# A change to a kernel

A Trainium2 kernel in raw Bass. Each change is traced through the code before it is run; then its result is given, and at the end why.

## The inputs

From the reference program:

~~~python
kernel_name = 'mk_macaron_d1_jaxref_r4_a65c74'
~~~

The reference program's inputs, by name, type and shape:

~~~text
L0_attn_x: float32 [8, 1024, 256]
L0_attn_gamma_h: float32 [256]
L0_attn_wq_h: float32 [256, 512]
L0_attn_wkv_h: float32 [256, 1024]
L0_attn_wo_h: float32 [512, 256]
L0_attn_ln_g: float32 [256]
L0_attn_ln_b: float32 [256]
L0_attn_wqkv_l: float32 [256, 1536]
L0_attn_wo_l: float32 [512, 256]
L0_attn_rt_q: float32 [256]
L0_attn_rt_kv: float32 [256]
L0_ffn_router_w: float32 [256, 8]
L0_ffn_router_b: float32 [8]
L0_ffn_W1: float32 [8, 256, 128]
L0_ffn_b1: float32 [8, 128]
L0_ffn_W2: float32 [8, 128, 256]
L0_ffn_b2: float32 [8, 256]
~~~

## The kernel

This version passes the check below. Parts that the changes do not touch are left out, as marked.

~~~python
from contextlib import ExitStack
import numpy as np
import concourse.bass as bass
from concourse import mybir
F32 = mybir.dt.float32
F32R = mybir.dt.float32r
BF16 = mybir.dt.bfloat16
U8 = mybir.dt.uint8
I32 = mybir.dt.int32
ALU = mybir.AluOpType
ACT = mybir.ActivationFunctionType
AX_X = mybir.AxisListType.X
P = 128
WIN = 64
KEYS = 4 * WIN
HALO = WIN
NSEL = 256
HEADS, DH = 8, 64
HP = HEADS // 2
# ... lines 20 to 22 left out
A_SLOTS, B_SLOTS = 8, 32
SLOTS = A_SLOTS + B_SLOTS
def build(nc, x_in, gamma_h, wq_h, wkv_h, wo_h, ln_g, ln_b, wqkv, wo_l, rt_q, rt_kv,
          router_w, router_b, w1, b1, w2, b2, out):
    pe, act, dve, pool, sp = nc.tensor, nc.scalar, nc.vector, nc.gpsimd, nc.sync
    ROWS, N, D = x_in.shape
    E, _, FF = w1.shape
    T = N // P
    C = D // P
    INNER = HEADS * DH
    HC = INNER // P
    TG = T // 2
    NG = TG * P
    ST = NSEL // P
# ... lines 37 to 43 stand in the diff
        def sem(name):
            return ctx.enter_context(nc.semaphore(name))
        base = -(-nc.sbuf_base // 64) * 64
        top = [base]
# ... lines 48 to 55 left out
        def sb(name, shape, dt=F32):
            name_of_last[0] = name
            size = int(np.prod(shape[1:])) * {BF16: 2, U8: 1}.get(dt, 4)
            return at(name, shape, dt, room(size))
        wqkv_s = [sb("wqkv_hi", [P, C, 3 * INNER], F32R), sb("wqkv_lo", [P, C, 3 * INNER], F32R)]
        wqh_s = sb("wqh", [P, C, INNER])
        wkvh_s = sb("wkvh", [P, C, 2 * INNER])
        wol_s = sb("wol", [P, HC, D])
        woh_s = sb("woh", [P, HC, D])
# ... lines 65 to 71 left out
        ident = sb("ident", [P, P])
# ... lines 73 to 76 left out
        mask = sb("mask", [P, 3, KEYS], BF16)
# ... lines 78 to 87 left out
        lrank = sb("lrank", [P, TG, E])
        l2nd = sb("l2nd", [P, TG, E])
        wt = sb("wt", [P, 2, TG])
        place_1 = sb("place_1", [P, TG, E])
# ... lines 92 to 99 stand in the diff
        xt = (at("xt_hi", [P, C, PADDED], F32R, xt_off), at("xt_lo", [P, C, PADDED], F32R, xt_off + C * PADDED * 4))
        seg = [xt_off + HALO * 4 + n * PADDED * 4 for n in range(4)]
        onehot = [[at(f"onehot{r}{h}", [P, TG, NSEL], F32R, seg[2 * r + h]) for h in range(2)] for r in range(2)]
        yr_off = room(2 * T * D * 4)
# ... lines 104 to 106 left out
        srow_off = room(2 * N * 4)
        srow = at("srow", [P, 2, N], F32, srow_off)
        z_row = at("z_row", [P, T, D], F32, srow_off)
        wst_off = x1_off
        n1, n2, n3, n4 = C * E * FF, E * D, C * 3 * INNER, C * E
        w1_st = at("w1_st", [P, C, E, FF], F32, yr_off)
        w2_st = at("w2_st", [P, E, D], F32, yr_off + n1 * 4)
        wqkv_st = at("wqkv_st", [P, C, 3 * INNER], F32, x1_off)
        rw_st = at("rw_st", [P, C, E], F32, y_off)
        b2_st = at("b2_st", [E, D], F32, y_off + 1024)
        iota_i = at("iota_i", [P, NSEL + ST], I32, y_off + 2048)
        z2 = top[0]
        qT = sb("qT", [P, HC, N])
        kT = sb("kT", [P, HC, PADDED])
# ... lines 121 to 127 stand in the diff
        rank_row = at("rank_row", [P, N], F32, hin_off)
        hq = sb("hq", [P, HC, NSEL])
        hk = sb("hk", [P, HC, NSEL])
        hv_off = room(ST * INNER * 4)
        hv = at("hv", [P, ST, INNER], F32, hv_off)
        junk = at("junk", [P, 2, N], U8, hv_off)
        sjunk = at("sjunk", [P, 2, D], U8, hv_off + 2 * N)
# ... lines 135 to 156 left out
        bank = [ctx.enter_context(nc.psum_tensor(f"bank{i}", [P, 512], F32)) for i in range(8)]
        def view(i, pattern, **kw):
            return bank[i][:, :].rearrange(pattern, **kw)
        s_const, s_small, s_late, s_wld = sem("const"), sem("small_ld"), sem("late_ld"), [sem(f"w_ld{i}") for i in range(5)]
        s_whi, s_wlo, s_wst, s_wback = sem("w_hi"), sem("w_lo"), sem("w_stored"), sem("w_back")
        s_gz = sem("gT_zero")
        s_ld = [sem(f"x_ld{i}") for i in range(3)]
        s_st = [sem(f"x_st{i}") for i in range(3)]
        s_rt, s_ex, s_gTh, s_gT = sem("route"), sem("exp2"), sem("gT_hi"), sem("gT_all")
        s_h, s_ge, s_hl, s_o, s_acc, s_ba = sem("hidden"), sem("gelu"), sem("h_lo"), sem("expert"), sem("acc"), sem("bias_acc")
        s_xhi, s_xlo = sem("xt_hi"), sem("xt_lo")
        s_bn = [sem(f"bn{i}") for i in range(3)]
        s_mv = [sem(f"mv_ready{i}") for i in range(3)]
        s_var = [sem(f"var{i}") for i in range(3)]
        s_rs = [sem(f"rs_ready{i}") for i in range(3)]
        s_rstd = [sem(f"rstd{i}") for i in range(3)]
        s_norm = [sem(f"normed{i}") for i in range(3)]
        s_full = sem("job_full")
        s_qkv, s_srow, s_rr, s_hin, s_hp = sem("qkv_left"), sem("srow_left"), sem("rank_row_left"), sem("hin"), sem("hp_left")
        s_ald = [sem(f"a_ld{i}") for i in range(2)]
        s_ast = [sem(f"a_st{i}") for i in range(2)]
# ... lines 178 to 184 stand in the diff
            own = [("gt", k, 0)] if s == 2 else [("bias", k, s - 6)] if s in (6, 7) else []
            return own + nxt
        def ffn_first(k):
            return [("T", k, 0), ("T", k, 1), ("lg", k, 0)]
        def items_of(b, a):
            if a < A_SLOTS:
                return (40 * (b - 1) + 32 + a, 10 * (b - 1) + 8 + a // HP, a % HP) if b > 0 else None
            return (40 * b + a - A_SLOTS, 10 * b + (a - A_SLOTS) // HP, (a - A_SLOTS) % HP) if b < ROWS else None
        def slots():
            for b in range(ROWS + 1):
                for a in range(SLOTS if b < ROWS else A_SLOTS):
                    yield b, a, 40 * (b - 1) + 32 + a
            for a in range(A_SLOTS, A_SLOTS + 12):
                yield ROWS, a, 40 * (ROWS - 1) + 32 + a
        def attn_jobs(b, a, j):
            jobs = []
            if a < A_SLOTS and b < ROWS:
                jobs += [("qkv", b, i) for i in range(3 * a, 3 * a + (4 if a == 7 else 3))]
            if a in (2, 3) and b > 0:
                jobs += [("rr", b - 1, a - 2)]
            s = a - A_SLOTS
            if 0 <= s < 4 and b < ROWS:
                jobs += [("srow", b, s)]
            if 6 <= s < 10 and b > 0:
                jobs += [("sc", b - 1, s - 6)]
            if b < ROWS:
                if s in (25, 26):
                    jobs += [("ga", b, s - 25)]
                if 27 <= s < 32:
# ... lines 214 to 223 stand in the diff
                return None, None
            b, i = divmod(j, 40)
            return 10 * b + i // HP, i % HP
        def heavy_tile(n):
            return n % 10 >= T
        def row_jobs0():
            return [("zt", 0, i) for i in range(4)]
        job_no = {}
        for k in range(GROUPS):
            for job in (ffn_first(0) if k == 0 else []):
                job_no[job] = len(job_no)
            for s in range(10):
                for job in ffn_jobs(k, s, GROUPS - 1):
                    job_no[job] = len(job_no)
        for job in row_jobs0():
            job_no[job] = len(job_no)
        for b_, a_, j_ in slots():
            for job in attn_jobs(b_, a_, j_):
                job_no[job] = len(job_no)
        for k in range(GROUPS, 2 * GROUPS):
            for job in (ffn_first(GROUPS) if k == GROUPS else []):
                job_no[job] = len(job_no)
# ... lines 246 to 248 left out
        def jbank(job):
            return 6 + job_no[job] % 2
        job_in_order = list(job_no)
        def left(job):
# ... lines 253 to 259 left out
            if kind == "bias":
# ... lines 261 to 269 left out
            if kind == "ga":
                return s_hin, 2 * x + i + 1
            if kind == "hp":
# ... lines 273 to 280 stand in the diff
        TILES = 10 * ROWS
        def light_before(n):
            return n // 10 * T + min(n % 10, T)
# ... lines 284 to 297 left out
        def sp_program():
# ... lines 299 to 335 left out
            for b in range(ROWS):
                sp.wait_ge(s_x2, T * (b + 1))
# ... lines 338 to 341 left out
                if b == ROWS - 2:
                    sp.wait_ge(s_pv, 40 * (ROWS - 1) + 32)
# ... lines 344 to 352 left out
            for i in range(2):
                sp.wait_ge(s_ast[i], 16 * (ROWS // 2))
# ... lines 355 to 368 left out
        def pe_program():
# ... lines 370 to 373 left out
            def claim(job):
                if job_no[job] >= 2:
                    pe.wait_ge(*left(job_in_order[job_no[job] - 2]))
                return jbank(job)
            def ffn_turn(k, pr):
                pe.wait_ge(s_norm[0], 2 * k + pr + 1)
                tb = claim(("T", k, pr))
# ... lines 381 to 384 left out
                ins.then_inc(s_full)
            def ffn_logits(k):
                pe.wait_ge(s_xlo, 2 * k + 2)
                tb = claim(("lg", k, 0))
# ... lines 389 to 395 left out
                ins.then_inc(s_full)
            def ffn_gates(k):
                pe.wait_ge(s_rt, NR * (k + 1))
                tb = claim(("gt", k, 0))
                for j in range(TG):
                    ins = pe.transpose(bank[tb][0:E, j * P:(j + 1) * P], gate[:, k % 2, j, :], ident[:, :])
                ins.then_inc(s_full)
            def ffn_bias(k, pr):
                pe.wait_ge(s_gT, k + 1)
                tb = claim(("bias", k, pr))
                for j in range(2):
                    ins = pe.matmul(bank[tb][:, j * D:(j + 1) * D], gT[:, 2 * pr + j, :], b2_s[:, :], start=True, stop=True)
                ins.then_inc(s_full)
            def ffn_group(k, last):
                cols = HALO + (k % 2) * NG
                for s in range(10):
# ... lines 412 to 421 left out
                    if s >= 2:
                        i = E * k + s - 2
                        pe.wait_ge(s_hl, i + 1)
                        for pr in range(2):
                            ob = 2 + 2 * (i % 2) + pr
# ... lines 427 to 442 left out
            def z_turn(b, i):
                pe.wait_ge(s_norm[2], 4 * b + i + 1)
                tb = claim(("zt", b, i))
# ... lines 446 to 449 left out
                ins.then_inc(s_full)
            def project(b, i):
# ... lines 452 to 455 left out
                tb = claim(("qkv", b, i))
                for c in range(C):
                    if i < 16:
                        g, kind, ch = i // 8, i // 4 % 2, i % 4
# ... lines 460 to 466 left out
                ins.then_inc(s_full)
            def score_rows(b, i):
                r, h = i // 2, i % 2
                pe.wait_ge(s_dot, 2 * T * (b + 1))
                tb = claim(("srow", b, i))
                for j in range(4):
                    ins = pe.transpose(bank[tb][:, j * P:(j + 1) * P], scol[:, r, 4 * h + j:4 * h + j + 1].broadcast_to([P, P]), ident[:, :])
                ins.then_inc(s_full)
            def rank_rows(b, h):
                pe.wait_ge(s_rk, NRK * (b + 1))
                tb = claim(("rr", b, h))
                for j in range(4):
                    ins = pe.transpose(bank[tb][:, j * P:(j + 1) * P], rank[:, 0, 4 * h + j:4 * h + j + 1].broadcast_to([P, P]), ident[:, :])
                ins.then_inc(s_full)
            def gather(b, r):
                pe.wait_ge(s_oh, 2 * b + r + 1)
                pe.wait_ge(s_ylo, T * (b + 1))
                tb = claim(("ga", b, r))
# ... lines 485 to 489 left out
                ins.then_inc(s_full)
            def heavy_project(b, i):
# ... lines 492 to 495 left out
                tb = claim(("hp", b, i))
                if i < 4:
                    w = wqh_s if r == 0 else wkvh_s
                    for j in range(2):
                        ch = 2 * (i % 2) + j
                        for c in range(C):
                            ins = pe.matmul(bank[tb][:, j * NSEL:(j + 1) * NSEL], w[:, c, ch * P:(ch + 1) * P], hin[r][:, c, :],
                                            start=(c == 0), stop=(c == C - 1))
                else:
                    for c in range(C):
                        ins = pe.matmul(bank[tb][:, :], hin[1][:, c, (i - 4) * P:(i - 3) * P], wkvh_s[:, c, INNER:2 * INNER],
                                        start=(c == 0), stop=(c == C - 1))
                ins.then_inc(s_full)
            def scatter(b, pr):
                pe.wait_ge(s_rh, 4 * b + pr + 1)
                pe.wait_ge(s_hol, ST * (b + 1))
                tb = claim(("sc", b, pr))
                for j in range(2):
                    for kk in range(ST):
                        for n in range(2):
# ... lines 516 to 523 stand in the diff
                if t < T:
                    if t == 0 and hp == 0:
                        pe.wait_ge(*left(("qkv", b, 24)))
                        pe.wait_ge(*left(("qkv", b, 23)))
                        if b == 0:
                            pe.wait_ge(s_halo, 2)
# ... lines 530 to 575 stand in the diff
                pe.wait_ge(s_oT, n + 1)
                tb = claim(("op", n, 0))
                w = woh_s if heavy_tile(n) else wol_s
                for ch in range(HC):
                    ins = pe.matmul(bank[tb][:, 0:D], oT_s[:, ch, :], w[:, ch, :], start=(ch == 0), stop=(ch == HC - 1))
                ins.then_inc(s_full)
            def job(kind, x, i):
                if kind == "qkv":
                    project(x, i)
                elif kind == "srow":
                    score_rows(x, i)
                elif kind == "rr":
                    rank_rows(x, i)
                elif kind == "ga":
                    gather(x, i)
                elif kind == "hp":
                    heavy_project(x, i)
                elif kind == "sc":
# ... lines 594 to 601 stand in the diff
            pe.wait_ge(s_wlo, 1)
            for pr in range(2):
                ffn_turn(0, pr)
            ffn_logits(0)
            pe.wait_ge(s_wlo, 6)
            for k in range(GROUPS):
                ffn_group(k, GROUPS - 1)
            for i in range(4):
                z_turn(0, i)
            for b, a, j in slots():
# ... lines 612 to 627 stand in the diff
                ffn_turn(GROUPS, pr)
            ffn_logits(GROUPS)
            pe.wait_ge(s_wback, 16 * 5)
            for k in range(GROUPS, 2 * GROUPS):
                ffn_group(k, 2 * GROUPS - 1)
        def act_program():
            def split(dst, src, ld, zero=False):
                act.wait_ge(*ld)
                act.activation(dst, src, ACT.Copy).then_inc(s_whi)
            def ffn_norm(k):
                act.wait_ge(s_rstd[0], k + 1)
                act.wait_ge(s_ld[k % 3], 16 * (k // 3 + 1))
                for q in range(TG):
                    if q % 2 == 0 and k != 0 and k != GROUPS:
                        act.wait_ge(s_full, job_no["T", k - 1, q // 2] + 1)
                    ins = act.activation(y_t[:, q, :], xb[k % 3][:, q, :], ACT.Identity, bias=stat[0]["nm"][:, q:q + 1], scale=stat[0]["rs"][:, q:q + 1])
                    if q % 2:
                        ins.then_inc(s_norm[0])
            def ffn_hi(k, pr):
                job = ("T", k, pr)
                act.wait_ge(s_full, job_no[job] + 1)
# ... lines 649 to 651 left out
                act.activation(xt[0][:, :, col:col + 2 * P], view(jbank(job), "p (c n) -> p c n", c=C), ACT.Copy).then_inc(s_xhi)
            def ffn_gates(k):
                job = ("gt", k, 0)
                act.wait_ge(s_full, job_no[job] + 1)
                if k % GROUPS > 0:
                    act.wait_ge(s_full, job_no["bias", k - 1, 1] + 1)
                gp = view(jbank(job), "p (t n) -> p t n", t=TG)[0:E]
                act.activation(gT[0:E, :, :], gp, ACT.Copy)
                act.activation(gT[64:64 + E, :, :], gp, ACT.Copy).then_inc(s_gTh)
            def ffn_gelu(i):
# ... lines 662 to 665 left out
                act.activation(hh[i % NH][:, :], bank[i % 2][:, :], ACT.Gelu, bias=b1_s[:, i % E:i % E + 1]).then_inc(s_ge)
# ... lines 667 to 677 left out
            def attn_y(p):
# ... lines 679 to 684 left out
                for q in range(TG):
                    ins = act.activation(y_row[:, g * TG + q, :], x1[b % 2][:, g * TG + q, :], ACT.Identity,
                                         bias=stat[1]["nm"][:, q:q + 1], scale=stat[1]["rs"][:, q:q + 1])
                ins.then_inc(s_norm[1])
            def attn_z(p):
# ... lines 690 to 694 left out
                for q in range(TG):
                    ins = act.activation(z_row[:, g * TG + q, :], y_row[:, g * TG + q, :], ACT.Identity,
                                         bias=stat[2]["nm"][:, q:q + 1], scale=stat[2]["rs"][:, q:q + 1])
                    if q % 2:
                        ins.then_inc(s_norm[2])
            def attn_yr(b, t):
                if t == 0:
                    act.wait_ge(s_dot, 2 * T * (b + 1))
                    act.wait_ge(s_rn, 5 * 2 * (b + 1))
                    if b > 0:
                        act.wait_ge(s_full, job_no["ga", b - 1, 1] + 1)
                act.activation(yr[0][:, t, :], y_row[:, t, :], ACT.Copy, scale=rn[:, t // TG, t % TG:t % TG + 1]).then_inc(s_yhi)
            def evac(kind, x, i):
# ... lines 708 to 710 left out
                act.wait_ge(s_full, job_no[job] + 1)
                pv = bank[jbank(job)]
                if kind == "zt":
# ... lines 714 to 716 left out
                    if x > 0 and i == 0:
                        act.wait_ge(s_full, job_no["ga", x - 1, 1] + 1)
# ... lines 719 to 726 left out
                elif kind == "qkv":
# ... lines 728 to 731 left out
                    if i < 16:
                        g, kk, ch = i // 8, i // 4 % 2, i % 4
# ... lines 734 to 737 left out
                    else:
                        if i == 16 and x > 0:
                            act.wait_ge(s_pv, 40 * x - 8)
                        ins = act.activation(V[:, i - 16, :], pv[:, :], ACT.Copy)
                    ins.then_inc(s_qkv)
                elif kind == "srow":
                    if x > 0 and i == 0:
                        act.wait_ge(s_full, job_no["zt", x, 3] + 1)
                    act.activation(srow[:, i // 2, (i % 2) * 512:(i % 2 + 1) * 512], pv[:, :], ACT.Copy).then_inc(s_srow)
                elif kind == "rr":
                    if i == 0:
                        act.wait_ge(s_full, job_no["hp", x, 5] + 1)
                    act.activation(rank_row[:, i * 512:(i + 1) * 512], pv[:, :], ACT.Copy).then_inc(s_rr)
                elif kind == "ga":
                    if i == 0 and x > 0:
                        act.wait_ge(s_rh, 4 * x)
                    for c in range(C):
                        ins = act.activation(hin[i][:, c, :], pv[:, c * NSEL:(c + 1) * NSEL], ACT.Copy, scale=gam_s[:, c:c + 1])
                    ins.then_inc(s_hin)
                elif kind == "hp":
                    if i < 4:
                        dst = hq if i < 2 else hk
                        act.activation(dst[:, 2 * (i % 2):2 * (i % 2) + 2, :], view(jbank(job), "p (j n) -> p j n", j=2), ACT.Copy,
                                       scale=DH ** -0.5 if i < 2 else 1.0).then_inc(s_hp)
                    else:
# ... lines 763 to 773 stand in the diff
                        act.wait_ge(s_full, job_no["sc", x // 10 - 1, 3] + 1)
# ... lines 775 to 797 stand in the diff
            act.dma_start(gam_s[:, :], gamma_h.rearrange("(c p) -> p c", p=P), allow_slow_non_contiguous=True).then_inc(s_small, 16)
            act.dma_start(lng_s[:, :], ln_g.rearrange("(c p) -> p c", p=P), allow_slow_non_contiguous=True).then_inc(s_small, 16)
            act.dma_start(lnb_s[:, :], ln_b.rearrange("(c p) -> p c", p=P), allow_slow_non_contiguous=True).then_inc(s_small, 16)
            act.dma_start(rt_s[:, 0, :], rt_q.rearrange("(a n) -> a n", a=1).broadcast_to([P, D]), allow_slow_non_contiguous=True).then_inc(s_small, 16)
            act.dma_start(rt_s[:, 1, :], rt_kv.rearrange("(a n) -> a n", a=1).broadcast_to([P, D]), allow_slow_non_contiguous=True).then_inc(s_small, 16)
# ... lines 803 to 810 left out
            for at_ in (0, 32):
                act.activation(b2_s[at_:at_ + E, :], b2_st[:, :], ACT.Copy).then_inc(s_whi)
# ... lines 813 to 821 left out
            for i in range(4):
                evac("zt", 0, i)
            for b, a, j in slots():
# ... lines 825 to 838 stand in the diff
                if b + 1 < ROWS and s in (15, 17):
                    attn_y(2 * (b + 1) + (s - 15) // 2)
                if b + 1 < ROWS and s in (25, 27):
# ... lines 842 to 847 left out
        def dve_program():
            def stats(i, n, tiles):
                if n > 0:
                    dve.wait_ge(s_mv[i], n)
                for j, tile in enumerate(tiles):
# ... lines 853 to 872 left out
            def ffn_route(k):
# ... lines 874 to 876 left out
                dve.wait_ge(s_full, job_no[job] + 1)
                dve.tensor_tensor(lg[:, :, :], lgp[:, :, 0, :], rb_s[:, :].unsqueeze(1).broadcast_to([P, TG, E]), ALU.add).then_inc(s_rt)
                dve.wait_ge(s_rt, n + 1)
                dve.tensor_tensor(lg[:, :, :], lgp[:, :, 1, :], lg[:, :, :], ALU.add).then_inc(s_rt)
                dve.wait_ge(s_rt, n + 2)
                dve.tensor_reduce(lmax[:, :], lg[:, :, :], AX_X, ALU.max).then_inc(s_rt)
# ... lines 883 to 887 left out
                dve.tensor_tensor(cmp_e[:, :, :, :], cmp_e[:, :, :, :], lower_e[:, :, :].unsqueeze(1).broadcast_to([P, TG, E, E]), ALU.mult).then_inc(s_rt)
                dve.wait_ge(s_rt, n + 6)
                dve.tensor_tensor(cmp_g[:, :, :, :], cmp_g[:, :, :, :], cmp_e[:, :, :, :], ALU.add).then_inc(s_rt)
                dve.wait_ge(s_rt, n + 7)
                dve.tensor_reduce(lrank[:, :, :], cmp_g[:, :, :, :], AX_X, ALU.add).then_inc(s_rt)
                dve.wait_ge(s_rt, n + 8)
                dve.scalar_tensor_tensor(out=l2nd[:, :, :], in0=lrank[:, :, :], scalar=1.0, in1=lg[:, :, :], op0=ALU.is_equal, op1=ALU.mult).then_inc(s_rt)
                dve.wait_ge(s_rt, n + 9)
                dve.tensor_reduce(t2nd[:, :], l2nd[:, :, :], AX_X, ALU.add).then_inc(s_rt)
                dve.wait_ge(s_rt, n + 10)
                dve.tensor_tensor(t2nd[:, :], t2nd[:, :], lmax[:, :], ALU.subtract).then_inc(s_rt)
            def ffn_gate(k):
                n = NR * k
                dve.wait_ge(s_ex, k + 1)
                dve.tensor_scalar(wt[:, 0, :], t2nd[:, :], 1.0, 2.0, ALU.add, ALU.mult).then_inc(s_rt)
                dve.wait_ge(s_rt, n + 12)
                dve.reciprocal(wt[:, 0, :], wt[:, 0, :]).then_inc(s_rt)
                dve.wait_ge(s_rt, n + 13)
                dve.tensor_tensor(wt[:, 1, :], t2nd[:, :], wt[:, 0, :], ALU.mult).then_inc(s_rt)
                dve.wait_ge(s_rt, n + 14)
                w_of = [wt[:, i, :].unsqueeze(2).broadcast_to([P, TG, E]) for i in range(2)]
                dve.scalar_tensor_tensor(out=place_1[:, :, :], in0=lrank[:, :, :], scalar=1.0, in1=w_of[1], op0=ALU.is_equal, op1=ALU.mult).then_inc(s_rt)
                g = gate[:, k % 2, :, :]
                dve.scalar_tensor_tensor(out=g, in0=lrank[:, :, :], scalar=0.0, in1=w_of[0], op0=ALU.is_equal, op1=ALU.mult).then_inc(s_rt)
                dve.wait_ge(s_rt, n + 16)
                dve.tensor_tensor(g, g, place_1[:, :, :], ALU.add).then_inc(s_rt)
# ... lines 914 to 918 left out
            def ffn_acc(k, e):
# ... lines 920 to 922 left out
                for t in range(TG):
# ... lines 924 to 930 left out
                    ob = 2 + 2 * (i % 2) + t // 2
                    dve.scalar_tensor_tensor(out=x, in0=bank[ob][:, (t % 2) * D:(t % 2 + 1) * D], scalar=gate[:, k % 2, t, e:e + 1], in1=x,
                                             op0=ALU.mult, op1=ALU.add).then_inc(s_acc)
            def ffn_bias(k, pr):
                job = ("bias", k, pr)
                dve.wait_ge(s_full, job_no[job] + 1)
                dve.wait_ge(s_acc, 4 * (E * k + 4 + pr) + 2 * pr + 2)
                here = xb[k % 3][:, 2 * pr:2 * pr + 2, :]
                dve.tensor_tensor(here, view(jbank(job), "p (t n) -> p t n", t=2), here, ALU.add).then_inc(s_ba)
# ... lines 940 to 957 left out
            def split(dst, src, hi, n):
                dve.wait_ge(s_whi, n)
                dve.tensor_tensor(dst, src, hi.bitcast(F32), ALU.subtract).then_inc(s_wlo)
# ... lines 961 to 968 left out
            def dots(b, t):
                dve.wait_ge(s_norm[1], 2 * b + t // TG + 1)
                if t == 0 and b > 0:
                    dve.wait_ge(s_full, job_no["srow", b - 1, 3] + 1)
                    dve.wait_ge(s_rk, NRK * b)
                if t == 0:
                    dve.wait_ge(s_xll, 4 * b + 4)
                    if b > 1:
                        dve.wait_ge(s_full, job_no["sc", b - 2, 3] + 1)
                for r in range(2):
# ... lines 979 to 981 left out
                    dve.tensor_tensor_reduce(scj[:, :], y_row[:, t, :], rt_s[:, r, :], 1.0, 0.0, ALU.mult, ALU.add, scol[:, r, t:t + 1]).then_inc(s_dot)
            def yr_lo(b, t):
                dve.wait_ge(s_yhi, T * b + t + 1)
                dve.scalar_tensor_tensor(out=yr[1][:, t, :], in0=y_row[:, t, :], scalar=rn[:, t // TG, t % TG:t % TG + 1],
                                         in1=yr[0][:, t, :].bitcast(F32), op0=ALU.mult, op1=ALU.subtract).then_inc(s_ylo)
            def rank_piece(b, i):
                r, t, half = i // 16, i % 16 // 2, i % 2
                n = NRK * b
                if i == 0:
                    for q in (2, 3):
                        dve.wait_ge(*left(("srow", b, q)))
                    if b > 0:
                        dve.wait_ge(s_rk, n)
                        dve.wait_ge(s_pv, 40 * b)
                        dve.wait_ge(s_full, job_no["rr", b - 1, 1] + 1)
# ... lines 997 to 1002 left out
                if half == 0:
# ... lines 1004 to 1007 left out
                    if t > 0:
                        dve.tensor_scalar(jk[:, 0:t * P], srow[:, r, 0:t * P], s, 0.0, ALU.is_gt, ALU.add, accum_out=k4[:, 0:1]).then_inc(s_rk)
                    if t < T - 1:
                        dve.tensor_scalar(jk[:, (t + 1) * P:N], srow[:, r, (t + 1) * P:N], s, 0.0, ALU.is_ge, ALU.add, accum_out=k4[:, 1:2]).then_inc(s_rk)
                else:
                    dve.scalar_tensor_tensor(out=sj[:, 0:P], in0=srow[:, r, d], scalar=s, in1=later[:, :],
                                             op0=ALU.is_ge, op1=ALU.mult, accum_out=k4[:, 2:3]).then_inc(s_rk)
                    dve.scalar_tensor_tensor(out=sj[:, P:2 * P], in0=srow[:, r, d], scalar=s, in1=not_later[:, :],
                                             op0=ALU.is_gt, op1=ALU.mult, accum_out=k4[:, 3:4]).then_inc(s_rk)
                    if t == T - 1:
                        dve.wait_ge(s_rk, rank_count(b, r, t, 1))
                        dve.tensor_reduce(rank[:, r, :], rank4[:, r, :, :], AX_X, ALU.add).then_inc(s_rk)
            def one_hots(b, r):
                dve.wait_ge(s_rk, rank_count(b, r, T - 1, 1) + 1)
                dve.wait_ge(s_full, job_no["qkv", b, 24] + 1)
# ... lines 1023 to 1025 left out
            def rank_hots(b, pr):
                dve.wait_ge(*left(("rr", b, 1)))
                dve.wait_ge(*left(("rr", b, 0)))
                if pr >= 2:
                    dve.wait_ge(s_full, job_no["sc", b, pr - 2] + 1)
                elif b > 0:
                    dve.wait_ge(s_full, job_no["sc", b - 1, pr + 2] + 1)
                if b + 1 < ROWS:
                    dve.wait_ge(s_xll, 4 * (b + 1) + pr % 2 + 3)
                    dve.wait_ge(s_dot, 2 * T * (b + 2))
                for kk in range(ST):
                    ins = dve.tensor_scalar(rank_hot[pr % 2][:, kk, :], rank_row[:, pr * 2 * P:(pr + 1) * 2 * P], iota_col[:, kk:kk + 1], None, ALU.is_equal)
# ... lines 1038 to 1069 stand in the diff
                if kind == "sc":
                    dve.wait_ge(s_full, job_no[job] + 1)
                    dve.wait_ge(s_x2, T * (x + 1))
                    here = x1[x % 2][:, 2 * i:2 * i + 2, :]
                    dve.tensor_tensor(here, view(jbank(job), "p (t n) -> p t n", t=2), here, ALU.add).then_inc(s_sca)
                elif kind == "op" and not heavy_tile(x):
                    b, t = divmod(x, 10)
                    dve.wait_ge(s_full, job_no[job] + 1)
                    dve.tensor_tensor(x1[b % 2][:, t, :], pv[:, 0:D], x1[b % 2][:, t, :], ALU.add).then_inc(s_x2)
                elif kind == "op":
                    b, t = divmod(x, 10)
                    dve.wait_ge(s_hhi, ST * b + t - T + 1)
                    dve.tensor_tensor(ho[1][:, t - T, :], pv[:, 0:D], ho[0][:, t - T, :].bitcast(F32), ALU.subtract).then_inc(s_hol)
# ... lines 1083 to 1102 left out
            for b, a, j in slots():
                s = a - A_SLOTS
                if 0 <= j < 40 * ROWS:
                    maxima(b, a)
                if b < ROWS and s < 0:
# ... lines 1108 to 1116 stand in the diff
                    for i in rank_pieces(s):
                        rank_piece(b, i)
                    if 5 <= s < 13:
# ... lines 1120 to 1122 left out
                if b + 1 < ROWS:
# ... lines 1124 to 1134 left out
        def pool_program():
            def rstd(i, n, after):
                t = stat[i]
                pool.wait_ge(s_mv[i], n + 1)
                if n > 0:
                    pool.wait_ge(s_norm[i], after)
                    pool.wait_ge(s_rstd[i], n)
                pool.tensor_scalar(t["vt"][:, :], t["mv"][:, :, 1], LN_EPS, None, ALU.add).then_inc(s_var[i])
                pool.tensor_scalar(t["nm"][:, :], t["mv"][:, :, 0], -1.0, None, ALU.mult).then_inc(s_var[i])
                pool.wait_ge(s_var[i], 2 * n + 1)
                pool.tensor_tensor(t["rs"][:, :], t["vt"][:, :], minus_half[:, :], ALU.pow).then_inc(s_rs[i])
                pool.wait_ge(s_rs[i], n + 1)
                pool.wait_ge(s_var[i], 2 * n + 2)
                pool.tensor_tensor(t["nm"][:, :], t["nm"][:, :], t["rs"][:, :], ALU.mult).then_inc(s_rstd[i])
            def row_norm(p):
                b, g = divmod(p, 2)
                n, mv = rn[:, g, :], stat[2]["mv"]
                pool.wait_ge(s_mv[2], p + 1)
                if b > 0:
                    pool.wait_ge(s_yhi, T * b)
                    pool.wait_ge(s_ylo, T * b)
                pool.tensor_tensor(n, mv[:, :, 0], mv[:, :, 0], ALU.mult).then_inc(s_rn)
                pool.wait_ge(s_rn, 5 * p + 1)
                pool.tensor_tensor(n, n, mv[:, :, 1], ALU.add).then_inc(s_rn)
                pool.wait_ge(s_rn, 5 * p + 2)
                pool.tensor_scalar(n, n, float(D), NORM_MIN ** 2, ALU.mult, ALU.max).then_inc(s_rn)
                pool.wait_ge(s_rn, 5 * p + 3)
                pool.tensor_tensor(n, n, minus_half[:, :], ALU.pow).then_inc(s_rn)
                pool.wait_ge(s_rn, 5 * p + 4)
                pool.tensor_scalar(n, n, float(D) ** 0.5, None, ALU.mult).then_inc(s_rn)
# ... lines 1165 to 1167 left out
            def ffn_group(k, last):
                for s in range(10):
                    if s == 0 and k < last:
                        rstd(0, k + 1, 2 * k + 2)
# ... lines 1172 to 1175 left out
                    if s == 9 and k < last:
                        exp2nd(k + 1)
            def xl_lo(b, i):
                job = ("zt", b, i)
# ... lines 1180 to 1188 stand in the diff
            pool.memset(ident[:], 0.0).then_inc(s_const)
            pool.memset(later[:], 0.0).then_inc(s_const)
            pool.memset(not_later[:], 1.0).then_inc(s_const)
            pool.memset(lower_e[:], 1.0).then_inc(s_const)
            pool.memset(minus_half, -0.5).then_inc(s_const)
            pool.memset(euler, float(np.e)).then_inc(s_const)
            pool.memset(mask[:], 0.0).then_inc(s_const)
            for part in xt:
                pool.memset(part[:, :, 0:HALO].bitcast(F32), 0.0)
                pool.memset(part[:, :, HALO + N:PADDED].bitcast(F32), 0.0)
# ... lines 1199 to 1203 left out
            pool.affine_select(out=ident[:, :], in_=ident[:, :], compare_op=ALU.not_equal, fill=1.0, base=0, pattern=[[-1, P]], channel_multiplier=1).then_inc(s_const)
# ... lines 1205 to 1208 left out
            pool.memset(mask[0:WIN, :, 3 * WIN:KEYS], MASKED).then_inc(s_const)
            pool.wait_ge(s_const, 18)
            pool.memset(mask[0:WIN, 0, 0:WIN], MASKED).then_inc(s_const)
            pool.wait_ge(s_const, 19)
            pool.memset(mask[WIN:P, :, 0:WIN], MASKED).then_inc(s_const)
            pool.wait_ge(s_const, 20)
            pool.memset(mask[WIN:P, 2, 3 * WIN:KEYS], MASKED).then_inc(s_const)
            pool.wait_ge(s_const, CONST)
            rstd(0, 0, 0)
            exp2nd(0)
            for k in range(GROUPS):
                ffn_group(k, GROUPS - 1)
                if k in (12, 13):
                    rstd(1, k - 12, k - 12)
                if k in (14, 15):
                    rstd(2, k - 14, 2 * (k - 14))
                    row_norm(k - 14)
            for i in range(4):
                xl_lo(0, i)
            pool.wait_ge(s_o, 2 * E * GROUPS)
            pool.wait_ge(s_full, job_no["bias", GROUPS - 1, 1] + 1)
            for i in range(3):
                pool.wait_ge(s_st[i], 16 * ((GROUPS - 1 - i) // 3 + 1))
# ... lines 1232 to 1245 stand in the diff
            exp2nd(GROUPS)
            for k in range(GROUPS, 2 * GROUPS):
                ffn_group(k, 2 * GROUPS - 1)
        pe_program()
# ... lines 1250 to 1271 left out
~~~

## The check

Each version is built for the chip and then run in the instruction-level simulator with its race detector on. The run must end, and the outputs must be finite and agree with the reference within bounds. A version can fail by a data race, a semaphore race, a deadlock, NaN or inf, wrong values, a read of memory that it has not written, or a refusal by the build. The simulator fills memory that was never written with NaN and refuses most reads of bytes that still belong to an earlier tile. The race detector takes semaphore waits and drains, with what follows from them, as order. Queue order serves between TensorE's matmuls and transposes, except in the row-tile case below; on another engine it does not order a compute instruction's write after an earlier compute instruction's read, whatever the distance. It also counts as data races, when nothing orders them, two engines on one PSUM bank and 32-partition quadrant, reads included; two matmuls from different row tiles of one tiling mode into one bank and quadrant; and two Pool instructions in which different Q7 cores both read or both write the same 16 partitions, the cores being counted from each operand's start partition. A wait on an engine's compute instruction covers its earlier compute instructions. Most reads of SBUF or PSUM bytes last written under another tensor's name are refused, padding included.

## Change 1, to the kernel above

~~~diff
--- before.py
+++ after.py
@@ -37,7 +37,8 @@
     PADDED = N + 2 * HALO
     GROUPS = 2 * ROWS
     NH = 3
-    NP = 3
+    NP = 4
+    NS = 3
     assert FF == P and KEYS == NSEL and HC == 4 and TG == 4 and C == 2
     ctx = ExitStack()
     with ctx:
@@ -92,8 +93,8 @@
         t2nd = sb("t2nd", [P, TG])
         gate = sb("gate", [P, 2, TG, E])
         nmax = sb("nmax", [P, 4, 2])
-        den = sb("den", [P, 2, HEADS])
-        rden = sb("rden", [P, HEADS])
+        den = sb("den", [P, 4, 2])
+        rden = sb("rden", [P, 4, 2])
         x1_off = room(2 * T * D * 4)
         x1 = [at(f"x1_{i}", [P, T, D], F32, x1_off + i * T * D * 4) for i in range(2)]
         xt_off = room(2 * C * PADDED * 4)
@@ -121,7 +122,6 @@
         V = sb("V", [P, T + 1, INNER])
         prob = [sb(f"prob{i}", [P, 2, KEYS]) for i in range(NP)]
         probT = [sb(f"probT{i}", [P, 4, P]) for i in range(2)]
-        o_s = sb("o_s", [P, INNER])
         oT_s = sb("oT_s", [P, HC, P])
         hin_off = room(2 * C * NSEL * 4)
         hin = [at(f"hin{r}", [P, C, NSEL], F32, hin_off + r * C * NSEL * 4) for r in range(2)]
@@ -178,7 +178,7 @@
         s_rn, s_xlf, s_xll, s_halo = sem("rn_step"), sem("xl_f"), sem("xl_lo"), sem("halo")
         s_dot, s_yhi, s_ylo = sem("dot"), sem("yr_hi"), sem("yr_lo")
         s_sim, s_nm, s_soft, s_tp, s_pt, s_pv = sem("sim"), sem("nmax_ready"), sem("soft"), sem("probT_p"), sem("probT_s"), sem("pv")
-        s_rden, s_on, s_oT, s_x2, s_hhi, s_hol = sem("rden_ready"), sem("o_normed"), sem("oT_ready"), sem("x2"), sem("ho_hi_ready"), sem("ho_lo_ready")
+        s_rden, s_pn, s_oT, s_x2, s_hhi, s_hol = sem("rden_ready"), sem("prob_normed"), sem("oT_ready"), sem("x2"), sem("ho_hi_ready"), sem("ho_lo_ready")
         s_rk, s_oh, s_rh, s_sca = sem("rank_step"), sem("onehot_ready"), sem("rank_hot_ready"), sem("scatter_add")
         def ffn_jobs(k, s, last):
             nxt = [] if k == last else [("T", k + 1, 0)] if s == 3 else [("T", k + 1, 1)] if s == 4 else [("lg", k + 1, 0)] if s == 8 else []
@@ -214,10 +214,9 @@
                     if s > 27 and b + 1 < ROWS:
                         jobs += [("zt", b + 1, s - 28)]
                     jobs += [("hp", b, i) for i in ((0,), (1,), (2, 3), (4,), (5,))[s - 27]]
-            for back, kind in ((4, "ot"), (5, "op")):
-                n, hp = tile_at(j - back)
-                if n is not None and hp == HP - 1:
-                    jobs += [(kind, n, 0)]
+            n, hp = tile_at(j - 6)
+            if n is not None and hp == HP - 1:
+                jobs += [("op", n, 0)]
             return jobs
         def tile_at(j):
             if not 0 <= j < 40 * ROWS:
@@ -273,8 +272,6 @@
                 return s_hp, 6 * x + i + 1
             if kind == "sc":
                 return s_sca, 4 * x + i + 1
-            if kind == "ot":
-                return s_oT, x + 1
             return (s_hol, ST * (x // 10) + x % 10 - T + 1) if heavy_tile(x) else (s_x2, light_before(x + 1))
         NR = 17
         NRK = 1 + 2 * (4 * T - 2) + 2
@@ -516,8 +513,6 @@
                             ins = pe.matmul(bank[tb][:, j * D:(j + 1) * D], rank_hot[pr % 2][:, kk, j * P:(j + 1) * P], ho[n][:, kk, :],
                                             start=(kk == 0 and n == 0), stop=(kk == ST - 1 and n == 1))
                 ins.then_inc(s_full)
-            def head(hp, h):
-                return hp // 2 * 4 + hp % 2 + 2 * h
             def scores(b, a):
                 j, n, hp = items_of(b, a)
                 t = n % 10
@@ -530,46 +525,40 @@
                 elif t == T and hp == 0:
                     for i in (4, 5):
                         pe.wait_ge(*left(("hp", b - 1, i)))
-                if j >= 2:
-                    if heavy_tile(tile_at(j - 2)[0]):
-                        pe.wait_ge(s_soft, j - 1)
+                for h in range(2):
+                    g = 2 * j + h
+                    if g >= NS:
+                        if heavy_tile(tile_at((g - NS) // 2)[0]):
+                            pe.wait_ge(s_soft, g - NS + 1)
+                        else:
+                            pe.wait_ge(s_nm, g - NS + 1)
+                    hs = slice(h * DH, (h + 1) * DH)
+                    if t < T:
+                        ins = pe.matmul(bank[g % NS][:, 0:KEYS], qT[hs, hp, t * P:(t + 1) * P], kT[hs, hp, t * P:t * P + KEYS], start=True, stop=True)
                     else:
-                        pe.wait_ge(s_nm, j - 1)
-                sv = view(j % 2, "p (h k) -> p h k", h=2)
-                for h in range(2):
-                    hs, ch = slice(hp % 2 * DH, (hp % 2 + 1) * DH), head(hp, h) // 2
-                    if t < T:
-                        ins = pe.matmul(sv[:, h, :], qT[hs, ch, t * P:(t + 1) * P], kT[hs, ch, t * P:t * P + KEYS], start=True, stop=True)
-                    else:
-                        ins = pe.matmul(sv[:, h, :], hq[hs, ch, (t - T) * P:(t - T + 1) * P], hk[hs, ch, :], start=True, stop=True)
-                ins.then_inc(s_sim)
+                        ins = pe.matmul(bank[g % NS][:, 0:KEYS], hq[hs, hp, (t - T) * P:(t - T + 1) * P], hk[hs, hp, :], start=True, stop=True)
+                    ins.then_inc(s_sim)
             def turn(j):
-                pe.wait_ge(s_soft, j + 1)
+                pe.wait_ge(s_pn, j + 1)
                 if j >= 2:
                     pe.wait_ge(s_pt, j - 1)
                 for h in range(2):
                     for kk in range(2):
-                        ins = pe.transpose(bank[2 + j % 2][:, (2 * h + kk) * P:(2 * h + kk + 1) * P], prob[j % NP][:, h, kk * P:(kk + 1) * P], ident[:, :])
+                        ins = pe.transpose(bank[3 + j % 2][:, (2 * h + kk) * P:(2 * h + kk + 1) * P], prob[j % NP][:, h, kk * P:(kk + 1) * P], ident[:, :])
                 ins.then_inc(s_tp)
             def values(j):
                 n, hp = tile_at(j)
-                t, ob = n % 10, 4 + n % 2
+                t = n % 10
                 pe.wait_ge(s_pt, j + 1)
-                if hp == 0 and n >= 2:
-                    pe.wait_ge(s_on, n - 1)
-                for h in range(2):
-                    hd = head(hp, h)
-                    hs = slice(hd * DH, (hd + 1) * DH)
-                    for kk in range(2):
-                        ins = pe.matmul(bank[ob][:, hs], probT[j % 2][:, 2 * h + kk, :], V[:, t + kk, hs] if t < T else hv[:, kk, hs],
-                                        start=(kk == 0), stop=(kk == 1))
+                if hp == 0 and n >= 1:
+                    pe.wait_ge(s_oT, n)
+                for kk in range(2):
+                    for h in range(2):
+                        hd = 2 * hp + h
+                        hs = slice(hd * DH, (hd + 1) * DH)
+                        ins = pe.matmul(bank[5][h * DH:(h + 1) * DH, hp * P:(hp + 1) * P], V[:, t + kk, hs] if t < T else hv[:, kk, hs],
+                                        probT[j % 2][:, 2 * h + kk, :], start=(kk == 0), stop=(kk == 1))
                 ins.then_inc(s_pv)
-            def out_turn(n):
-                pe.wait_ge(s_on, n + 1)
-                tb = claim(("ot", n, 0))
-                for ch in range(HC):
-                    ins = pe.transpose(bank[tb][:, ch * P:(ch + 1) * P], o_s[:, ch * P:(ch + 1) * P], ident[:, :])
-                ins.then_inc(s_full)
             def out_proj(n):
                 if n == 0:
                     pe.wait_ge(s_late, 64)
@@ -594,8 +583,6 @@
                     scatter(x, i)
                 elif kind == "zt":
                     z_turn(x, i)
-                elif kind == "ot":
-                    out_turn(x)
                 else:
                     out_proj(x)
             pe.wait_ge(s_const, CONST)
@@ -612,16 +599,16 @@
                 todo = attn_jobs(b, a, j)
                 for n, what in enumerate(todo[0:1]):
                     job(*what)
-                if 0 <= j - 2 < 40 * ROWS:
-                    turn(j - 2)
+                if 0 <= j - 3 < 40 * ROWS:
+                    turn(j - 3)
                 for n, what in enumerate(todo[1:2]):
                     job(*what)
                 if 0 <= j < 40 * ROWS:
                     scores(b, a)
                 for n, what in enumerate(todo[2:3]):
                     job(*what)
-                if 0 <= j - 3 < 40 * ROWS:
-                    values(j - 3)
+                if 0 <= j - 4 < 40 * ROWS:
+                    values(j - 4)
                 for n, what in enumerate(todo[3:]):
                     job(*what)
             for pr in range(2):
@@ -763,11 +750,6 @@
                         if i == 4:
                             act.wait_ge(s_rk, NRK * (x + 1))
                         act.activation(hv[:, i - 4, :], pv[:, :], ACT.Copy).then_inc(s_hp)
-                elif kind == "ot":
-                    if x >= 1:
-                        act.wait_ge(s_full, job_no["op", x - 1, 0] + 1)
-                    ins = act.activation(oT_s[:, :, :], view(jbank(job), "p (c n) -> p c n", c=HC), ACT.Copy)
-                    ins.then_inc(s_oT)
                 else:
                     n = x % 10 - T
                     if n == 0 and x >= 10:
@@ -775,23 +757,27 @@
                     act.activation(ho[0][:, n, :], pv[:, 0:D], ACT.Copy).then_inc(s_hhi)
             def exps(b, a):
                 j, n, hp = items_of(b, a)
-                act.wait_ge(s_nm, j + 1)
-                if j >= NP:
+                if j >= 4:
+                    act.wait_ge(s_rden, j - 3)
+                light = n % 10 < T
+                if not light:
                     act.wait_ge(s_tp, j - NP + 1)
-                if hp == 0 and n >= 2:
-                    act.wait_ge(s_on, n - 1)
-                light = n % 10 < T
-                src = prob[j % NP] if light else view(j % 2, "p (h k) -> p h k", h=2)
                 for h in range(2):
-                    hd = hp // 2 * 4 + hp % 2 + 2 * h
-                    ins = act.activation(prob[j % NP][:, h, :], src[:, h, :], ACT.Exp, bias=nmax[:, j % 4, h:h + 1], scale=-1.0 if light else 1.0,
-                                         accum_out=den[:, n % 2, hd:hd + 1])
-                ins.then_inc(s_soft)
+                    g = 2 * j + h
+                    act.wait_ge(s_nm, g + 1)
+                    src = prob[j % NP][:, h, :] if light else bank[g % NS][:, 0:KEYS]
+                    act.activation(prob[j % NP][:, h, :], src, ACT.Exp, bias=nmax[:, j % 4, h:h + 1], scale=-1.0 if light else 1.0,
+                                   accum_out=den[:, j % 4, h:h + 1]).then_inc(s_soft)
             def turned(j):
                 act.wait_ge(s_tp, j + 1)
                 if j >= 2:
                     act.wait_ge(s_pv, j - 1)
-                act.activation(probT[j % 2][:, :, :], view(2 + j % 2, "p (a n) -> p a n", a=4), ACT.Copy).then_inc(s_pt)
+                act.activation(probT[j % 2][:, :, :], view(3 + j % 2, "p (a n) -> p a n", a=4), ACT.Copy).then_inc(s_pt)
+            def values_left(n):
+                act.wait_ge(s_pv, 40 * (n // 10) + 4 * (n % 10) + HP)
+                if n >= 1:
+                    act.wait_ge(s_full, job_no["op", n - 1, 0] + 1)
+                act.activation(oT_s[:, :, :], view(5, "p (c n) -> p c n", c=HC), ACT.Copy).then_inc(s_oT)
             act.dma_start(rb_s[:, :], router_b.rearrange("(a n) -> a n", a=1).broadcast_to([P, E]), allow_slow_non_contiguous=True).then_inc(s_small, 16)
             act.dma_start(b1_s[:, :], b1.rearrange("e f -> f e"), allow_slow_non_contiguous=True).then_inc(s_small, 16)
             act.dma_start(b2_st[:, :], b2).then_inc(s_small, 16)
@@ -825,14 +811,17 @@
                 todo = attn_jobs(b, a, j)
                 for what in todo[0:1]:
                     evac(*what)
-                if 0 <= j - 2 < 40 * ROWS:
-                    turned(j - 2)
+                if 0 <= j - 3 < 40 * ROWS:
+                    turned(j - 3)
                 for what in todo[1:2]:
                     evac(*what)
                 if 0 <= j < 40 * ROWS:
                     exps(b, a)
                 for what in todo[2:]:
                     evac(*what)
+                n, hp = tile_at(j - 4)
+                if n is not None and hp == HP - 1:
+                    values_left(n)
                 s = a - A_SLOTS
                 if b < ROWS and 4 <= s < 12:
                     attn_yr(b, s - 4)
@@ -1038,32 +1027,25 @@
                 ins.then_inc(s_rh)
             def maxima(b, a):
                 j, n, hp = items_of(b, a)
-                dve.wait_ge(s_sim, j + 1)
+                t = n % 10
                 if j >= 4:
-                    dve.wait_ge(s_soft, j - 3)
-                sv = view(j % 2, "p (h k) -> p h k", h=2)
-                t = n % 10
-                if t < T:
-                    if j >= NP:
-                        dve.wait_ge(s_tp, j - NP + 1)
-                    which = 0 if t == 0 else 2 if t == T - 1 else 1
-                    for h in range(2):
-                        ins = dve.tensor_tensor_reduce(prob[j % NP][:, h, :], sv[:, h, :], mask[:, which, :], -1.0, 3e38, ALU.add, ALU.min, nmax[:, j % 4, h:h + 1])
-                else:
-                    ins = dve.tensor_reduce(nmax[:, j % 4, :], sv, AX_X, ALU.max, negate=True)
-                ins.then_inc(s_nm)
-            def o_norm(n):
-                j = n // 10 * 40 + n % 10 * HP + HP - 1
-                dve.wait_ge(s_soft, j + 1)
-                if n > 0:
-                    dve.wait_ge(s_on, n)
-                dve.reciprocal(rden[:, :], den[:, n % 2, :]).then_inc(s_rden)
-                dve.wait_ge(s_pv, j + 1)
-                dve.wait_ge(s_rden, n + 1)
-                if n > 0:
-                    dve.wait_ge(s_full, job_no["ot", n - 1, 0] + 1)
-                dve.tensor_tensor(o_s[:, :].rearrange("p (h d) -> p h d", h=HEADS), view(4 + n % 2, "p (h d) -> p h d", h=HEADS),
-                                  rden[:, :].unsqueeze(2).broadcast_to([P, HEADS, DH]), ALU.mult).then_inc(s_on)
+                    dve.wait_ge(s_soft, 2 * (j - 3))
+                if t < T and j >= NP:
+                    dve.wait_ge(s_tp, j - NP + 1)
+                which = 0 if t == 0 else 2 if t == T - 1 else 1
+                for h in range(2):
+                    g = 2 * j + h
+                    dve.wait_ge(s_sim, g + 1)
+                    if t < T:
+                        ins = dve.tensor_tensor_reduce(prob[j % NP][:, h, :], bank[g % NS][:, 0:KEYS], mask[:, which, :], -1.0, 3e38, ALU.add, ALU.min, nmax[:, j % 4, h:h + 1])
+                    else:
+                        ins = dve.tensor_reduce(nmax[:, j % 4, h:h + 1], bank[g % NS][:, 0:KEYS], AX_X, ALU.max, negate=True)
+                    ins.then_inc(s_nm)
+            def reciprocals(j):
+                dve.wait_ge(s_soft, 2 * (j + 1))
+                if j >= 4:
+                    dve.wait_ge(s_pn, j - 3)
+                dve.reciprocal(rden[:, j % 4, :], den[:, j % 4, :]).then_inc(s_rden)
             def evac(kind, x, i):
                 job = (kind, x, i)
                 pv = bank[jbank(job)]
@@ -1108,9 +1090,8 @@
                     dots(b, a)
                 for what in attn_jobs(b, a, j):
                     evac(*what)
-                n, hp = tile_at(j - 3)
-                if n is not None and hp == HP - 1:
-                    o_norm(n)
+                if 0 <= j - 1 < 40 * ROWS:
+                    reciprocals(j - 1)
                 if b > 0 and 5 <= s < 9:
                     rank_hots(b - 1, s - 5)
                 if b < ROWS:
@@ -1180,9 +1161,9 @@
                 pool.wait_ge(*left(job))
                 col = HALO + i * 2 * P
                 pool.tensor_tensor(xt[1][:, :, col:col + 2 * P], xf_t[i % 2][:, :, :], xt[0][:, :, col:col + 2 * P].bitcast(F32), ALU.subtract).then_inc(s_xll)
-            def zero_halo(first):
-                for n, side in enumerate((slice(0, HALO), slice(HALO + N, PADDED))):
-                    pool.memset(kT[:, :, side], 0.0).then_inc(s_halo)
+            def prob_norm(j):
+                pool.wait_ge(s_rden, j + 1)
+                pool.tensor_tensor(prob[j % NP][:, :, :], prob[j % NP][:, :, :], rden[:, j % 4, :].unsqueeze(2).broadcast_to([P, 2, KEYS]), ALU.mult).then_inc(s_pn)
             n = 0
             pool.memset(gT[:].bitcast(F32), 0.0).then_inc(s_const)
             pool.memset(b2_s[:].bitcast(F32), 0.0).then_inc(s_const)
@@ -1232,14 +1213,19 @@
             pool.wait_ge(s_wst, 16 * 5)
             pool.memset(kT[:, :, 0:HALO], 0.0).then_inc(s_halo)
             pool.memset(kT[:, :, HALO + N:PADDED], 0.0).then_inc(s_halo)
-            for b in range(1, ROWS):
-                rstd(1, 2 * b, 2 * b)
-                rstd(1, 2 * b + 1, 2 * b + 1)
-                for p in (2 * b, 2 * b + 1):
-                    rstd(2, p, 2 * p)
-                    row_norm(p)
-                for i in range(4):
-                    xl_lo(b, i)
+            for b, a, j in slots():
+                s = a - A_SLOTS
+                if 0 <= j - 1 < 40 * ROWS:
+                    prob_norm(j - 1)
+                if b + 1 < ROWS:
+                    if s in (14, 16):
+                        rstd(1, 2 * (b + 1) + (s - 14) // 2, 2 * (b + 1) + (s - 14) // 2)
+                    if s in (20, 26):
+                        p = 2 * (b + 1) + (s - 20) // 6
+                        rstd(2, p, 2 * p)
+                        row_norm(p)
+                    if 28 <= s < 32:
+                        xl_lo(b + 1, s - 28)
             pool.wait_ge(s_pv, 40 * (ROWS - 1) + 32)
             pool.memset(gT[:].bitcast(F32), 0.0).then_inc(s_gz)
             rstd(0, GROUPS, 2 * GROUPS)
~~~

### Trace

1. Diff, in order.
   - NP goes 3→4 and NS=3 is new.
   - `den` and `rden` become [P,4,2].
   - `o_s` goes and prob3 comes.
   - `s_on` goes and `s_pn` comes.
   - The "ot" jobs go; "op" moves from j-5 to j-6, and `left` loses "ot".
   - `head` goes; scores use one bank per head (`g % NS`, banks 0-2).
   - `turn` uses banks 3/4. `values` writes oT directly into bank 5, and `out_turn` goes.
   - PE lags become turn j-3, values j-4.
   - ACT: the "ot" evacuation goes, `exps` counts `s_soft` per head, `turned` reads banks 3/4, and `values_left` is new.
   - DVE: `maxima` counts per head; `reciprocals` replaces `o_norm`.
   - Pool: `zero_halo` goes, `prob_norm` comes, and row work is spread over slots.

2. Space. prob3 adds 2*256*4 = 2048 bytes and `o_s` frees 512*4 = 2048. `den` shrinks 64→32 bytes and `rden` stays 32. Nothing grows.

3. Head layout. Head 2hp+h now comes from partitions h*64 of chunk hp for q and k, and from V columns (2hp+h)*64. The output is V^T (64 x keys) times probT (keys x queries), placed at partitions h*64, columns hp*128. That is row hp*128+h*64 = 64*head of the transposed output. `out_proj` reads `oT_s[:, ch, :]` against `w[:, ch, :]`, so the indices match.

4. Do the interleaved groups in bank 5 clear each other? The order is kk=0 h=0 (start), kk=0 h=1 (start), then both kk=1. The Trainium skill's page "PSUM — Partial Sum Buffer" says a start clears bits over the bank times the quadrants written. h=0 writes quadrants 0-1 and h=1 writes 2-3. The start for hp=1 clears bits under finished hp=0 columns, whose data stay. Both matmuls use all 128 rows, so they share a row tile and differ only in column tile. All 512 columns are written before ACT reads.

5. Scores from different row tiles. Head h=0 uses rows 0-63 and h=1 rows 64-127. The pair g, g+1 is in different banks. g=0 and g=3 share bank 0 from different row tiles; g=3 waits `s_nm >= 1`, after DVE waited `s_sim >= 1`. For a heavy g-3, `s_soft >= g-2` covers DVE's read and ACT's read. At the light/heavy border g=64, (64-3)//2=30 is light, so `s_nm >= 62`; at g=67, j=32 is heavy, so `s_soft >= 65`. Each matches its last reader.

6. Bank 2 at first use: g=2 has no bank wait. Could FFN expert sums still be read there? i=126 used banks 2 and 3, read by DVE. Before g=0 PE waits `s_halo, 2`. Pool increments that after waits on `s_st[i]` for 16*((15-i)//3+1), that is all group stores, group 15 included. The SP waits before a store are left out; a store of group 15 follows its last accumulation if the passing results are right. Banks 3, 4 and 5 come behind `s_pn` and `s_pt`, which descend from DVE's maxima after the FFN.

7. prob ring, NP=4. At j=4 DVE writes prob0 after `s_tp >= 1`, so turn(0) has read it. ACT's light exp waits `s_nm` per head, which inherits that; heavy exp waits `s_tp` itself. Pool's `prob_norm(j)` waits `s_rden >= j+1`, and DVE issued that after `s_soft >= 2(j+1)`. PE turns after `s_pn >= j+1`. At j=319 the counts are 640, 320, 320. prob3 is written at j=3 before any read.

8. Small tiles.
   - nmax[j%4]: DVE waits `s_soft >= 2(j-3)`, so exps(j-4) is done.
   - den[j%4]: ACT waits `s_rden >= j-3`, so reciprocals(j-4) has read.
   - rden[j%4]: DVE waits `s_pn >= j-3`, so prob_norm(j-4) has read. All are exact.

9. probT and the turn banks. turn(j) waits `s_pt >= j-1`, so turned(j-2) left the bank. turned(j) waits `s_pv >= j-1`, so values(j-2) read probT. These hold for banks 3/4 as for 2/3.

10. Bank 5 and `oT_s`. `values_left(n)` waits `s_pv >= 4n+4`, then full of op n-1 before overwriting `oT_s`. values at hp=0 of n+1 waits `s_oT >= n+1`. With last item j0 of tile n, values run at slot j0+4, `values_left` at the end of ACT slot j0+4, the next values at j0+5, and op n at j0+6. Op n-1 was at j0+2. No cycle arises.

11. Main loop for deadlock. At PE slot j, turn(j-3) needs prob_norm(j-3), which Pool does at slot j-2 after DVE's reciprocals at slot j-2. These need exps(j-3), ACT slot j-3. Exps(j) heavy needs turn(j-4), PE slot j-1. DVE's reciprocals(j-1) at slot j needs ACT slot j-1. All point backward. A third job's claim waits only on a job ACT or DVE can evacuate without scores of a later slot.

12. Later lags against other waits. `rank_piece` 0 waits `s_pv >= 40b`; values(40b-1) now runs at s=3. It also waits srow 3, itself a job of s=3, and PE's slot 3 needs nothing DVE would do later. V's overwrite at i=16 (slot j=40x-3) waits `40x-8`, met at slot 40x-5. Heavy tile 10b-1 projects at j=40b+5, s=5; the first "sc" is at s=6. In the tail, op 79 is at j=325 and slots run to 331.

13. Pool row work. At s=14 Pool has done the norm for j-1, so PE and DVE may reach about slot s=16. ACT's `attn_y` is at 15 and 17, behind Pool's 14 and 16; `rstd(1, odd)` at 16 needs `attn_y` of 15. Pool's 20 and 26 precede `attn_z` at 25 and 27, and `rstd(2, odd)` at 26 needs the one of 25. `row_norm` needs `s_yhi` and `s_ylo`, both finished by about s=12. xl_lo at 28..31 follows zt of the same slots, and dots at the next row's a=0 waits `s_xll 4b+4` after 31. DVE's stats slots (lines 1124 to 1134) are left out. If they lay beyond the reach, a cycle could close; no printed line shows that.

14. Pool's operands. `prob` and `rden` are SBUF fp32 at start partition 0, so each Q7 core stays on its own 16 partitions and PSUM is not touched. The page "GPSIMD Engine Reference" warns only of cores reading what a different core wrote; that does not arise here.

15. Return to the FFN. Banks 0-2 are free after turn(319) waits `s_pn >= 320`, banks 3/4 after `s_pt`, and bank 5 after op 79 waits `s_oT >= 80`. Pool's gT clear now comes after its slot loop. A wait on `s_gz` inside another engine's loop would matter, but the visible consumers come afterwards. kT halos are zeroed once, and the removed `zero_halo` has no printed call.

16. Weighing. No printed line gives a race, a wrong index or a cycle. The riskiest new access is the score at g=2 in bank 2, closed by `pe.wait_ge(s_halo, 2)`. The remaining doubt is the unseen placement of DVE's statistics against Pool's new slots. The forecast is a pass.

Verdict before the run: it passes the check (chance of passing: 77 in 100).

### Result

The version passed the check. It also gave the right result on a Trainium2 chip.

## Why change 1 passed

A near version deadlocked:

~~~text
DeadlockException: Deadlock detected!
simulate(): machine quiescent with 10 timeline(s) still parked — deadlock:
  Core 0: PE waits for PL, PL waits for ACT, ACT waits for PE.
  Core 0: PE is stuck at I-4312 (EventSemaphore, just before kernel.py:547): prob_normed (Sem173) is 22 and must be >= 23. PL I-31382 (TensorTensor, kernel.py:1166) would add 1, but comes 12 instructions after I-31361, where PL is stuck; 297 more instructions would add to it.
[cut]
~~~

From that version to this one:

~~~diff
--- before.py
+++ after.py
@@ -1221,6 +1221,6 @@
                     if s in (14, 16):
                         rstd(1, 2 * (b + 1) + (s - 14) // 2, 2 * (b + 1) + (s - 14) // 2)
-                    if s in (20, 22):
-                        p = 2 * (b + 1) + (s - 20) // 2
+                    if s in (20, 26):
+                        p = 2 * (b + 1) + (s - 20) // 6
                         rstd(2, p, 2 * p)
                         row_norm(p)
~~~

Pool now serves both the attention pipeline and the row statistics, so a statistic issued too early blocks `prob_norm`. The risk is `rstd(2, p, 2 * p)` for odd p: its `pool.wait_ge(s_norm[i], after)` needs the previous group's `attn_z`, which ACT issues at s = 25.

In the near version Pool asked for this at s = 22. In row 0, j = s, so only `prob_norm(21)` and its predecessors were done: `prob_normed` is 22, as the message says. PE's `turn(22)`, in slot 25, needs 23. The increment Pool would add comes 12 instructions after its stall. ACT's `turned(22)` stands in slot 25 ahead of `attn_z(2)` and needs that turn. So PL waits for ACT, ACT for PE and PE for PL. The message names the engines and PE's semaphore; that Pool waits for `s_norm[2] >= 6` and ACT for `s_tp >= 23` is likely, read from the code.

`if s in (20, 26):` with `p = 2 * (b + 1) + (s - 20) // 6` keeps it right. By s = 26 Pool has issued 26 norms, ACT can finish slot 25, and the second statistic still precedes the `attn_z` of slot 27. The rule is the code's: each engine issues its queue in order, so a wait must not need work that sits behind it through other engines.

The trace in hindsight. The forecast was right. Step 13 decided it: "`rstd(2, odd)` at 26 needs the one of 25" is exactly the dependence that the near version broke at s = 22. It stopped short of showing that ACT reaches slot 25: that needs 23 norms, and Pool has issued 26 by then. Step 16 named the bank 2 score as riskiest; the near run points to Pool's slots instead. Step 13's doubt about DVE's statistics slots, which are left out, is settled by the pass, as is step 6's reliance on unseen SP waits before the stores, and step 15's reliance on visible consumers of the `gT` clear.

To carry over. When row work is interleaved into an engine's per-item loop that other engines wait on, find for each added wait the slot where its producer issues, and check that this slot can be reached with only the items the waiting engine has already finished.
